# Re-placing the low-part subtraction of the normalised activations within the first group's Vector block loop, with a matching Tensor-engine wait in the router

A Trainium2 kernel in raw Bass, reviewed for correctness before it was run.

## The reference

~~~python
import numpy as np
import jax
import jax.numpy as jnp
def _softmax(x, axis=-1):
    return jax.nn.softmax(x, axis=axis)
def _gelu(x):
    return jax.nn.gelu(x, approximate=True)
def _silu(x):
    return jax.nn.silu(x)
def _sigmoid(x):
    return jax.nn.sigmoid(x)
def _layernorm(x, axis=-1, eps=1e-05):
    m = jnp.mean(x, axis=axis, keepdims=True)
    v = jnp.var(x, axis=axis, keepdims=True)
    return (x - m) / jnp.sqrt(v + eps)
def _scatter_add(tgt, idx, src, axis=0):
    return tgt.at[idx].add(src)
def _segment_sum(src, seg, n):
    return jax.ops.segment_sum(src, seg, n)
kernel_name = 'mk_xattn_ffn_d1_seqx_r8_4abb95'
def setup_inputs(seed: int=0):
    np.random.seed(seed)
    _w = jnp.asarray
    def _rec_inputs():
        import jax
        import jax.numpy as jnp
        _rk = jax.random.key(seed)
        x = 0.0003765 + 1 * jax.random.normal(jax.random.fold_in(_rk, 1), (8, 128, 256), jnp.float32)
        _lenS = 128 - jax.random.randint(jax.random.fold_in(_rk, 7), (8,), 0, max(1, 128 // 4) + 1, jnp.int32)
        _lenS2 = 128 - jax.random.randint(jax.random.fold_in(_rk, 8), (8,), 0, max(1, 128 // 4) + 1, jnp.int32)
        _ctx_2048P = jax.random.normal(jax.random.fold_in(_rk, 11), (8, 16, 256), jnp.float32)
        _ctx_2048c = jax.random.dirichlet(jax.random.fold_in(_rk, 511), 0.3 * jnp.ones((16,), jnp.float32), (8, 128))
        _ctx_2048t = jnp.einsum('bsk,bkd->bsd', _ctx_2048c, _ctx_2048P)
        _ctx_2048t = _ctx_2048t * jax.lax.rsqrt(jnp.mean(jnp.square(_ctx_2048t)) + 1e-12) * 0.953939
        ctx_2048 = -0.000292821 + 1.00034 * (_ctx_2048t + 0.3 * jax.random.normal(jax.random.fold_in(_rk, 611), (8, 128, 256), jnp.float32))
        return (x, ctx_2048)
    x, ctx_2048 = _rec_inputs()
    def _L0_xattn_setup():
        import jax, jax.numpy as jnp
        import numpy as np
        key = jax.random.key(seed)
        k1, k2, k3, k4, k5 = jax.random.split(key, 5)
        B, D_MODEL, L = (2, 128, 256)
        HEAD_DIM = 8
        H = D_MODEL // HEAD_DIM
        return {'k': jax.random.normal(k1, (B, D_MODEL, L), dtype=jnp.float32), 'v': jax.random.normal(k2, (B, D_MODEL, L), dtype=jnp.float32), 'q': jax.random.normal(k3, (B, D_MODEL, L), dtype=jnp.float32), 'ssm_kernel': jax.random.normal(k4, (H, L), dtype=jnp.float32), 'D': jax.random.normal(k5, (H,), dtype=jnp.float32), 'head_dim': HEAD_DIM}
    _L0_xattn_all = _L0_xattn_setup()
    _L0_xattn_in = {k: v for k, v in _L0_xattn_all.items() if k in ('ssm_kernel', 'D')}
    del _L0_xattn_all
    def _L0_ffn_setup():
        import jax, jax.numpy as jnp
        import numpy as np
        H, F, E, K = (256, 128, 16, 4)
        ROUTED_SCALE = 1.0
        key = jax.random.key(seed)
        ks = jax.random.split(key, 9)
        s = 0.02
        return {'x': jax.random.normal(ks[0], (4, 64, H), jnp.float32), 'router_w': jax.random.normal(ks[1], (E, H), jnp.float32) * s, 'router_bias': jnp.zeros((E,), jnp.float32), 'expert_gate_w': jax.random.normal(ks[2], (E, F, H), jnp.float32) * s, 'expert_up_w': jax.random.normal(ks[3], (E, F, H), jnp.float32) * s, 'expert_down_w': jax.random.normal(ks[4], (E, H, F), jnp.float32) * s, 'shared_gate_w': jax.random.normal(ks[5], (F, H), jnp.float32) * s, 'shared_up_w': jax.random.normal(ks[6], (F, H), jnp.float32) * s, 'shared_down_w': jax.random.normal(ks[7], (H, F), jnp.float32) * s}
    _L0_ffn_all = _L0_ffn_setup()
    _L0_ffn_in = {k: v for k, v in _L0_ffn_all.items() if k in ('router_w', 'router_bias', 'expert_gate_w', 'expert_up_w', 'expert_down_w', 'shared_gate_w', 'shared_up_w', 'shared_down_w')}
    del _L0_ffn_all
    return {'x': x, 'ctx_2048': ctx_2048, 'L0_xattn_ssm_kernel': _L0_xattn_in['ssm_kernel'], 'L0_xattn_D': _L0_xattn_in['D'], 'L0_ffn_router_w': _L0_ffn_in['router_w'], 'L0_ffn_router_bias': _L0_ffn_in['router_bias'], 'L0_ffn_expert_gate_w': _L0_ffn_in['expert_gate_w'], 'L0_ffn_expert_up_w': _L0_ffn_in['expert_up_w'], 'L0_ffn_expert_down_w': _L0_ffn_in['expert_down_w'], 'L0_ffn_shared_gate_w': _L0_ffn_in['shared_gate_w'], 'L0_ffn_shared_up_w': _L0_ffn_in['shared_up_w'], 'L0_ffn_shared_down_w': _L0_ffn_in['shared_down_w']}
def reference(x, ctx_2048, L0_xattn_ssm_kernel, L0_xattn_D, L0_ffn_router_w, L0_ffn_router_bias, L0_ffn_expert_gate_w, L0_ffn_expert_up_w, L0_ffn_expert_down_w, L0_ffn_shared_gate_w, L0_ffn_shared_up_w, L0_ffn_shared_down_w):
    import jax
    import jax.numpy as jnp
    def _L0_xattn_ref(k, v, q, ssm_kernel, D, head_dim):
        import jax, jax.numpy as jnp
        import numpy as np
        B, HD, L = k.shape
        H = HD // head_dim
        fft_size = 2 * L
        k_ = k.reshape(B, H, head_dim, L)
        v_ = v.reshape(B, H, head_dim, L)
        q_ = q.reshape(B, H, head_dim, L)
        kv = jnp.einsum('bhil,bhjl->bijhl', k_, v_)
        kv_f = jnp.fft.rfft(kv, n=fft_size)
        kernel_f = jnp.fft.rfft(ssm_kernel, n=fft_size)
        y = jnp.fft.irfft(kv_f * kernel_f, n=fft_size)[..., :L]
        out = y + kv * D[None, None, None, :, None]
        out = jnp.einsum('bijhl,bhil->bjhl', out, q_)
        out = jnp.transpose(out, (0, 2, 1, 3)).reshape(B, H * head_dim, L)
        return out.astype(k.dtype)
    def _L0_ffn_ref(x, router_w, router_bias, expert_gate_w, expert_up_w, expert_down_w, shared_gate_w, shared_up_w, shared_down_w):
        import jax, jax.numpy as jnp
        import numpy as np
        H, F, E, K = (256, 128, 16, 4)
        ROUTED_SCALE = 1.0
        orig_shape = x.shape
        h = x.reshape(-1, orig_shape[-1])
        T = h.shape[0]
        logits = h @ router_w.T
        scores = jax.nn.sigmoid(logits)
        choice = scores + router_bias[None, :]
        _, topk_idx = jax.lax.top_k(choice, K)
        topk_w = jnp.take_along_axis(scores, topk_idx, axis=1)
        topk_w = topk_w / (topk_w.sum(-1, keepdims=True) + 1e-20)
        topk_w = topk_w * ROUTED_SCALE
        comb = jnp.zeros((T, E), h.dtype).at[jnp.arange(T)[:, None], topk_idx].set(topk_w)
        g = jnp.einsum('th,efh->tef', h, expert_gate_w)
        u = jnp.einsum('th,efh->tef', h, expert_up_w)
        a = jax.nn.silu(g) * u
        routed = jnp.einsum('tef,te,ehf->th', a, comb, expert_down_w)
        shared = jax.nn.silu(h @ shared_gate_w.T) * (h @ shared_up_w.T) @ shared_down_w.T
        return (routed + shared).reshape(orig_shape)
    x = x + _L0_xattn_ref(ctx_2048, ctx_2048, _layernorm(x, axis=-1), L0_xattn_ssm_kernel, L0_xattn_D, 8)
    x = x + _L0_ffn_ref(_layernorm(x, axis=-1), L0_ffn_router_w, L0_ffn_router_bias, L0_ffn_expert_gate_w, L0_ffn_expert_up_w, L0_ffn_expert_down_w, L0_ffn_shared_gate_w, L0_ffn_shared_up_w, L0_ffn_shared_down_w)
    return x
_drawn_inputs = setup_inputs
def setup_inputs(seed=0):
    import zlib
    import numpy as np
    out = dict(_drawn_inputs(seed))
    spreads = {'L0_ffn_router_bias': (0.0, 0.8)}
    factors = {'L0_ffn_router_w': 8.0,
     'L0_ffn_expert_gate_w': 8.0,
     'L0_ffn_expert_up_w': 8.0,
     'L0_ffn_expert_down_w': 8.0,
     'L0_ffn_shared_gate_w': 8.0,
     'L0_ffn_shared_up_w': 8.0,
     'L0_ffn_shared_down_w': 8.0}
    for name, (base, spread) in spreads.items():
        noise = np.random.default_rng([zlib.crc32(name.encode()), seed]).standard_normal(out[name].shape)
        drawn = base * np.exp(spread * noise) if base else spread * noise
        out[name] = jnp.asarray(drawn.astype(out[name].dtype))
    for name, factor in factors.items():
        out[name] = (out[name] * factor).astype(out[name].dtype)
    return out
~~~

## The kernel before

This version passed the check below.

Parts that the change does not touch are left out, as marked.

~~~python
from contextlib import ExitStack
import concourse.bass as bass
from concourse import mybir
from concourse.alu_op_type import AluOpType as ALU
F32 = mybir.dt.float32
F32R = mybir.dt.float32r
ACT = mybir.ActivationFunctionType
AX_X = mybir.AxisListType.X
P = 128
B = 8
L = 256
CH = L // P
HEADS = 16
HD = 8
PAIRS = HD * (HD + 1) // 2
E = 16
TOPK = 4
F = 128
WE = 6 * P
GU = 4 * P
GROUPS = [4, 4]
NG = len(GROUPS)
NBM = max(GROUPS)
B0 = [sum(GROUPS[:g]) for g in range(NG)]
STEPS = E + 1
HB = 4
BLOCKS = HEADS // HB
POOL_TERMS = 3
WARM_UP = 37
KVJ = 2
KV0 = 4
BC = HB * HD
ROWS = (STEPS - 2) // 3
LOOP_E = 3
AFTER = 2 + LOOP_E * BLOCKS
RING = 3
NTM = NBM * P
TOKEN_HALVES = (slice(0, NTM // 2), slice(NTM // 2, NTM))
R_LAST = (NG * STEPS - 1) % RING
EPS = 1e-5
SENT = -3.0e38
TAKEN = -1.0e38
SCW = E + TOPK
PAIR_AT = [sum(HD - e for e in range(d)) for d in range(HD)]
def build(nc, kpad, dskip, d_rows, ctx_t, x_nat, x_t, w_all, router_t, bias_rows, out_t):
    with ExitStack() as ctx:
        def sb(name, shape, dt=F32):
            return ctx.enter_context(nc.sbuf_tensor(name, shape, dt))
        def sem(name):
            return ctx.enter_context(nc.semaphore(name))
# ... lines 51 to 57 left out
        W = NBM * CH * PAIRS
        ZW = NBM * CH * BC
        kv = sb("kv", [P, 2, HB, W])
        Y = sb("Y", [P, 2, HB, W])
        Z = sb("Z", [P, 2, HD, ZW])
# ... lines 63 to 100 left out
        acc = [ctx.enter_context(nc.psum_tensor(f"acc{c}", [P, 512], F32)) for c in range(CH)]
        G = ctx.enter_context(nc.psum_tensor("G", [P, 512], F32))
        U = ctx.enter_context(nc.psum_tensor("U", [P, 512], F32))
        CB = ctx.enter_context(nc.psum_tensor("CB", [P, 512], F32))
        C = [ctx.enter_context(nc.psum_tensor(f"C{i}", [P, 512], F32)) for i in range(3)]
        cw_dram = nc.dram_tensor("combine_rows", (NG, E, NTM), F32, kind="Internal")
        toep_dram = nc.dram_tensor("toep_rows", (HEADS, P + L), F32, kind="Internal")
# ... lines 108 to 215 left out
        TERMS = [(d, d, 0, d) for d in range(HD)] + [(d, HD - d, d, 0) for d in range(1, HD)]
# ... lines 217 to 464 left out
            act.wait_ge(s_ctx[1], 16)
            squares(1, 0, 0)
            act.wait_ge(s_terms, 2)
            act.wait_ge(s_pterms, 1)
            evacuate(0, 3, 1, conv_bank, 0, 2)
            norm_block(0)
            x1_block(1)
            evacuate(0, 3, 1, conv_bank, 2)
            h_hi_block(0)
            act.wait_ge(s_w[0], 16)
            gate_up_hi(0, 0)
            down_hi(0, 0)
            norm_block(1)
            x1_block(2)
            h_hi_block(1)
            act.wait_ge(s_terms, 3)
            act.wait_ge(s_pterms, 2)
            evacuate(1, 0, 0, idle_bank, 0, 2)
            norm_block(2)
            evacuate(1, 0, 0, idle_bank, 2)
            h_hi_block(2)
            act.wait_ge(s_w[1], 16)
            gate_up_hi(1, 1)
            norm_block(3)
            h_hi_block(3)
            scores(0)
            for g in range(NG):
                n0 = g * STEPS
                nxt = g + 1 < NG
                silu(g, n0)
                gate_up_hi((n0 + 2) % RING, 2)
                down_hi((n0 + 1) % RING, 1)
                act_hi(g, n0, n0 % RING)
                silu(g, n0 + 1, routed_bank(g))
                combine_in_place(g)
                if g == 0:
                    act.wait_ge(s_w[2], 16)
                    act.wait_ge(s_toep, 16)
                def turn(k, conv):
                    for j in range(LOOP_E):
                        n = n0 + 2 + j
                        silu(g, k * LOOP_E + n)
                        gate_up_hi((n + 2) % RING, k * LOOP_E + (4 + j))
                        down_hi((n + 1) % RING, k * LOOP_E + (3 + j))
                        if conv and j == 2:
                            act.wait_ge(s_terms, k + (BLOCKS * (g + 1) + 1))
                            evacuate(g + 1, k + 1, 0, conv_bank)
                        act_hi(g, k * LOOP_E + n, n % RING)
                        if conv and j == 0:
                            nc.scalar.copy(toep_w[:, :, :].rearrange("p h l -> p (h l)"),
                                           toep[:, bass.ds(k * HB * L + HB * L, HB * L)]).then_inc(s_tw, 1)
                gate_up_hi((n0 + 3) % RING, 3)
                down_hi((n0 + 2) % RING, 2)
                act_hi(g, n0 + 1, (n0 + 1) % RING)
                with act.Fori(0, BLOCKS - 1) as k:
                    turn(k, nxt)
                turn(BLOCKS - 1, False)
                for s in range(AFTER, STEPS):
                    n = n0 + s
                    silu(g, n)
                    if s + 2 < STEPS or nxt:
                        gate_up_hi((n + 2) % RING, (s + 2) % STEPS)
                    if s + 1 < STEPS or nxt:
                        down_hi((n + 1) % RING, (s + 1) % STEPS)
                    if s + 1 < STEPS or nxt:
                        act_hi(g, n, n % RING)
                    if nxt and s == 14:
                        normalise(6, lambda b: hn[:, b, :], x1_row)
                    if nxt and s == 15:
                        act.wait_ge(s_htp, BLOCKS + 1)
                        nc.scalar.copy(hhi[:, 1, 0, :], C[2][:, :]).then_inc(s_hh, 1)
                        nc.scalar.copy(hhi[:, 1, 1, :], C[0][:, :]).then_inc(s_hh, 1)
                if nxt:
                    scores(g + 1)
            for i, t in enumerate(TOKEN_HALVES):
                act.wait_ge(s_a_last, i + 1)
                nc.scalar.copy(ahi[:, R_LAST, t], av[:, R_LAST, t]).then_inc(s_ah_last, 1)
        @block.vector
        def _(dve):
            tt = nc.vector.tensor_tensor
            chain = [0]
            def link(ins):
                chain[0] += 1
                ins.then_inc(s_chain, 1)
                dve.wait_ge(s_chain, chain[0])
            def statistics(i, rows):
                c, n = lncols(i)
                for b in range(n):
                    ins = nc.vector.bn_stats(stats[:, b, :], rows(b))
                link(ins)
                for b in range(n):
                    ins = nc.vector.bn_aggr(mv[:, c + b, :], stats[:, b, :])
                link(ins)
                nc.vector.tensor_scalar(veps[:, c:c + n], mv[:, c:c + n, 1], EPS, None,
                                        ALU.add).then_inc(s_var, 1)
            def did(ins):
                chain[0] += 1
                ins.then_inc(s_chain, 1)
                return chain[0]
            def norm_bias(i):
                dve.wait_ge(s_rstd, i + 1)
                c, n = lncols(i)
                nc.vector.scalar_tensor_tensor(out=nbias[:, c:c + n], in0=mv[:, c:c + n, 0], scalar=-1.0,
                                               in1=rstd[:, c:c + n], op0=ALU.mult, op1=ALU.mult).then_inc(s_nb, 1)
            def add_to_x(g, k, buf):
                z = Z[:, buf, 0, :].rearrange("p (b c n) -> p b c n", c=CH, n=BC)
                if g == 0:
                    x = x1_first[:, k].rearrange("p c (b n) -> p c b n", n=BC)
                    z = z.rearrange("p b c n -> p c b n")
                else:
                    x = x1T[:, gsl(g), bass.ds(k * BC, BC)].rearrange("p (b c) n -> p b c n", c=CH)
                tt(x, x, z, ALU.add).then_inc(s_x1, 1)
            def first_terms(k):
                dve.wait_ge(s_y, HB * (k + 1))
                if k >= 2:
                    dve.wait_ge(s_xsum, k - 1)
                if k == 0:
                    ins = terms(tt, 0, k, k % 2, 0, len(TERMS))
                else:
                    terms(tt, 0, k, k % 2, 0, HD)
                    ins = terms(tt, 0, k, k % 2, HD + POOL_TERMS, len(TERMS))
                ins.then_inc(s_terms, 1)
            def first_block(k):
                z = Z[:, k % 2]
                c, _ = lncols(2 + k - 1)
                if k < BLOCKS:
                    first_terms(k)
                if k >= 1:
                    dve.wait_ge(s_xn, k)
                    seen = did(nc.vector.bn_stats(stats[:, 0, :], xn_bank(k - 1)[:, 0:L]))
                if 2 <= k < BLOCKS:
                    h_lo_block(k - 2)
                if k >= 1:
                    dve.wait_ge(s_chain, seen)
                    seen = did(nc.vector.bn_aggr(mv[:, c, :], stats[:, 0, :]))
                if k < BLOCKS:
                    dve.wait_ge(s_terms, k + 1)
                    if k == 0:
                        four = did(tt(z[:, 0:4, :], z[:, 0:4, :], z[:, 4:8, :], ALU.add))
                    else:
                        dve.wait_ge(s_pterms, k)
                        four = did(tt(z[:, 2:4, :], z[:, 2:4, :], z[:, 6:8, :], ALU.add))
                if k >= 1:
                    dve.wait_ge(s_chain, seen)
                    nc.vector.tensor_scalar(veps[:, c:c + 1], mv[:, c:c + 1, 1], EPS, None, ALU.add).then_inc(s_var, 1)
                if k < BLOCKS:
                    if k >= 1:
                        dve.wait_ge(s_zp, k)
                    dve.wait_ge(s_chain, four)
                    tt(z[:, 0:2, :], z[:, 0:2, :], z[:, 2:4, :], ALU.add).then_inc(s_two, 1)
                if k == BLOCKS:
                    h_lo_block(k - 2)
                if k >= 1:
                    norm_bias(2 + k - 1)
                if k == BLOCKS - 1:
                    dve.wait_ge(s_two, BLOCKS)
                    link(tt(z[:, 0, :], z[:, 0, :], z[:, 1, :], ALU.add))
                    add_to_x(0, k, k % 2)
            def next_terms(g, k, first, last):
                return terms(tt, g, k, 0, first, last)
            def next_sums(g, k):
                z = Z[:, 0]
                for i, half in enumerate((4, 2, 1)):
                    if i == 0:
                        dve.wait_ge(s_terms, k + (BLOCKS * g + 1))
                    else:
                        dve.wait_ge(s_sum, 3 * k + (3 * BLOCKS * (g - 1) + i))
                    tt(z[:, 0:half, :], z[:, 0:half, :], z[:, half:2 * half, :], ALU.add).then_inc(s_sum, 1)
                dve.wait_ge(s_sum, 3 * k + (3 * BLOCKS * (g - 1) + 3))
                add_to_x(g, k, 0)
            def down_lo(n, r, s):
                dve.wait_ge(s_wdh, n + 1)
                tt(wlo[:, r, GU:WE], wcols(s, GU, WE - GU), whi[:, r, GU:WE].bitcast(F32),
                   ALU.subtract).then_inc(s_wdl, 1)
            def activations(g, n, r, at, uses=None, last=False, up_bank=U):
                nt = GROUPS[g] * P
                dve.wait_ge(s_silu, n + 1)
                gate = sg
                if at is not None:
                    if uses is None:
                        dve.wait_ge(s_spr, g + 1)
                        weights = CB[:, 0:nt]
                    else:
                        dve.wait_ge(s_cw[r], uses)
                        weights = cw_all(r)[:, 0:nt]
                    tt(tw[:, 0:nt], sg[:, 0:nt], weights, ALU.mult).then_inc(s_t, 1)
                    dve.wait_ge(s_t, at + 1)
                    gate = tw
                dve.wait_ge(s_u, n + 1)
                if last:
                    for t in TOKEN_HALVES:
                        tt(av[:, r, t], gate[:, t], up_bank[:, t], ALU.mult).then_inc(s_a_last, 1)
                else:
                    tt(av[:, r, 0:nt], gate[:, 0:nt], up_bank[:, 0:nt], ALU.mult).then_inc(s_a, 1)
            def loaded(g, s):
                return 16 * (ROWS * g + (s - 2) // RING + 1)
            def h_lo_block(k):
                dve.wait_ge(s_hh, k + 1)
                tt(hlo[:, 0, :, k * P:(k + 1) * P], acc[k % 2][:, 0:L].rearrange("p (c n) -> p c n", c=CH),
                   hhi[:, 0, :, k * P:(k + 1) * P].bitcast(F32), ALU.subtract).then_inc(s_hl, 1)
            def sum_logits(g, bank):
                dve.wait_ge(s_lg, g + 1)
                parts = bank[:, 0:NBM * 2 * E].rearrange("p (b i e) -> p b i e", i=2, e=E)
                link(nc.vector.tensor_copy(logits[:, :, :], parts[:, :, 0, :]))
                tt(logits[:, :, :], logits[:, :, :], parts[:, :, 1, :], ALU.add).then_inc(s_lsum, 1)
            def combine(g):
                n = GROUPS[g]
                dve.wait_ge(s_sc, g + 1)
                dve.wait_ge(s_cinit, 2)
                link(tt(choice[:, 0:n, 0:E], score[:, 0:n, :],
                        bias[:, :].unsqueeze(1).to_broadcast([P, n, E]), ALU.add))
                for b in range(n):
                    ins = nc.vector.max(top[:, b, :], choice[:, b, 0:E])
                link(ins)
                link(nc.vector.memset(top[:, 0:n, TOPK:8], SENT))
                for b in range(n):
                    ins = nc.vector.match_replace(out=left[:, b, :], in_to_replace=top[:, b, :],
                                                  in_values=choice[:, b, :], imm_value=TAKEN)
                link(ins)
                link(tt(chosen[:, 0:n, :], choice[:, 0:n, 0:E], left[:, 0:n, 0:E], ALU.not_equal))
                link(tt(wts[:, 0:n, :], score[:, 0:n, :], chosen[:, 0:n, :], ALU.mult))
                summed = did(nc.vector.tensor_reduce(tot[:, 0:n], wts[:, 0:n, :], AX_X, ALU.add))
                activations(g, g * STEPS, g * STEPS % RING, None)
                dve.wait_ge(s_chain, summed)
                link(nc.vector.tensor_scalar(tot[:, 0:n], tot[:, 0:n], 1e-20, None, ALU.add))
                link(nc.vector.reciprocal(tinv[:, 0:n], tot[:, 0:n]))
                inverse = tinv[:, 0:n].unsqueeze(2).to_broadcast([P, n, E])
                whole = comb[:, 0:n, CW0:CW0 + E].bitcast(F32)
                tt(whole, wts[:, 0:n, :], inverse, ALU.mult)
                link(tt(comb[:, 0:n, 0:E], wts[:, 0:n, :], inverse, ALU.mult))
                tt(comb[:, 0:n, E:2 * E], whole, comb[:, 0:n, 0:E].bitcast(F32),
                   ALU.subtract).then_inc(s_cx, 1)
            def result(g):
                for c in range(CH):
                    dve.wait_ge(s_acc, CH * g + c + 1)
                    if g == 0:
                        x = x1_first[:, :, c, :]
                        y = acc[c][:, :].rearrange("p (k n) -> p k n", k=BLOCKS)
                    else:
                        x = x1T[:, gsl(g), :].rearrange("p (b c) n -> p c b n", c=CH)[:, c]
                        y = acc[c][:, :].rearrange("p (b n) -> p b n", n=P)
                    tt(x, y, x, ALU.add).then_inc(s_res, 1)
            nc.vector.memset(comb[:, :, :].bitcast(F32), 0.0).then_inc(s_cinit, 1)
            nc.vector.memset(choice[:, :, :], SENT).then_inc(s_cinit, 1)
            dve.wait_ge(s_x[0], 16)
            statistics(0, lambda b: xnat[:, b, :])
            dve.wait_ge(s_dcol, 16)
            dve.wait_ge(s_const, 1)
            tt(d_diag, flip[:, :].unsqueeze(1).to_broadcast([P, HB, P]),
               dcol[:, 0:HB].unsqueeze(2).to_broadcast([P, HB, P]), ALU.mult).then_inc(s_ddiag, 1)
            dve.wait_ge(s_ctx[0], 16)
            x = ctxT[:, gsl(0), 0:BC].rearrange("p c (h i) -> p h c i", i=HD)
            dst = kv[:, 0, :, :].rearrange("p h (c n) -> p h c n", n=PAIRS)
            for d in range(1, KV0):
                ins = tt(dst[:, :, :, PAIR_AT[d]:PAIR_AT[d] + HD - d], x[:, :, :, 0:HD - d], x[:, :, :, d:HD], ALU.mult)
                if d == 1:
                    dve.wait_ge(s_k, 32)
                    tt(krow[:, P:P + 1], krow[:, P:P + 1], drow[:, :], ALU.add).then_inc(s_kd, 1)
                    norm_bias(0)
            ins.then_inc(s_kv0, 1)
            dve.wait_ge(s_toep0, 16)
            dve.wait_ge(s_ddiag, 1)
            tt(toep_h[:, 0:HB, 0:P], toep_h[:, 0:HB, 0:P], d_diag, ALU.add).then_inc(s_tdiag, 1)
            dve.wait_ge(s_x[1], 16)
            statistics(1, lambda b: xnat[:, NBM + b, :])
            dve.wait_ge(s_rhi, 1)
            tt(router_w[:, :, E:2 * E], rraw[:, :].rearrange("p (c e) -> p c e", c=CH),
               router_w[:, :, 0:E].bitcast(F32), ALU.subtract).then_inc(s_rlo, 1)
            dve.wait_ge(s_qtp, 2)
            nc.vector.tensor_copy(query_half(0, 1), acc[1][:, :]).then_inc(s_q1, 1)
            norm_bias(1)
            dve.wait_ge(s_q1, 1)
            dve.wait_ge(s_q, 1)
            dve.wait_ge(s_xT[0], 16)
            for k in range(BLOCKS + 1):
                first_block(k)
            dve.wait_ge(s_w[0], 16)
            down_lo(0, 0, 0)
            dve.wait_ge(s_bias, 16)
            dve.wait_ge(s_const, 3)
            nc.vector.tensor_copy(sel[:, :], selcol[:, 0:1].to_broadcast([P, P])).then_inc(s_sel, 1)
            h_lo_block(BLOCKS - 1)
            combine(0)
            for g in range(NG):
                n0 = g * STEPS
                nxt = g + 1 < NG
                down_lo(n0 + 1, (n0 + 1) % RING, 1)
                if g:
                    result(g - 1)
# ... lines 754 to 796 left out
        def _(pe):
# ... lines 798 to 833 left out
                mm(out, ident[:, :], z[1], start=False, stop=True).then_inc(s_xsum, 1)
            def x1_rows_block(k):
                if k < BLOCKS - 1:
                    pe.wait_ge(s_x1f, k + 1)
                else:
                    pe.wait_ge(s_x1, 1)
                for c in range(CH):
                    ins = nc.tensor.transpose(xn_bank(k)[:, c * P:(c + 1) * P], x1_first[:, k, c, :], ident[:, :])
                ins.then_inc(s_xn, 1)
            def h_block(k):
                pe.wait_ge(s_norm, k + 1)
                if k == 0:
                    pe.wait_ge(s_q, NG)
                if k >= 2:
                    pe.wait_ge(s_hl, k - 1)
                for c in range(CH):
                    ins = nc.tensor.transpose(acc[k % 2][:, c * P:(c + 1) * P], hn[:, 0, c * P:(c + 1) * P],
                                              ident[:, :])
                ins.then_inc(s_htp, 1)
            def product3(out, whi_, wlo_, xhi, xlo, start, stop):
                mm(out, whi_, xhi, start=start, stop=False, skip_group_check=True)
                mm(out, whi_, xlo, start=False, stop=False, skip_group_check=True)
                return mm(out, wlo_, xhi, start=False, stop=stop, skip_group_check=True)
            def router_first(b, lo_count=None):
                out = C[0][:, b * E:(b + 1) * E]
                for c in range(CH):
                    h = hhi[:, 0, c, b * P:(b + 1) * P]
                    mm(out, h, router_w[:, c, 0:E], start=(c == 0), stop=False)
                    mm(out, h, router_w[:, c, E:2 * E], start=False, stop=False)
                if lo_count is not None:
                    pe.wait_ge(s_hl, lo_count)
                for c in range(CH):
                    ins = mm(out, hlo[:, 0, c, b * P:(b + 1) * P], router_w[:, c, 0:E], start=False,
                             stop=(c == CH - 1))
                return ins
            def router(g, b, bank):
                at = b * 2 * E
                for c in range(CH):
                    h1, h2 = (t[:, g % 2, c, b * P:(b + 1) * P] for t in (hhi, hlo))
                    mm(bank[:, at:at + 2 * E], h1, router_w[:, c, :], start=(c == 0), stop=False,
                       skip_group_check=True)
                    ins = mm(bank[:, at:at + E], h2, router_w[:, c, 0:E], start=False, stop=(c == CH - 1),
                             skip_group_check=True)
                return ins
            def combine_turned(g):
                pe.wait_ge(s_cx, g + 1)
                for b in range(GROUPS[g]):
                    ins = nc.tensor.transpose(C[2][:, b * P:(b + 1) * P], comb[:, b, :].bitcast(F32), ident[:, :])
                ins.then_inc(s_ctp, 1)
            def spread(g):
                pe.wait_ge(s_comb, g + 1)
                pe.wait_ge(s_sel, 1)
                if g:
                    pe.wait_ge(s_t, (g - 1) * E + 1)
                mm(CB[:, 0:GROUPS[g] * P], sel[:, :], combT[:, 0:GROUPS[g] * P], start=True,
                   stop=True).then_inc(s_spr, 1)
            def hidden(g, r, half, out, t=slice(0, NTM)):
                for c in range(CH):
                    at = (2 * half + c) * P
                    ins = product3(out[:, t], whi[:, r, at:at + P], wlo[:, r, at:at + P],
                                   hhi[:, g % 2, c, t], hlo[:, g % 2, c, t], c == 0, c == CH - 1)
                return ins
            def gate(g, n, r, bank=G):
                pe.wait_ge(s_wgl, n + 1)
                hidden(g, r, 0, bank).then_inc(s_g, 1)
            def up(g, r, bank=U):
                hidden(g, r, 1, bank).then_inc(s_u, 1)
            def down(g, n, r, first=False, last=False, with_spread=False):
                nt = GROUPS[g] * P
                pe.wait_ge(s_ah, n + 1)
                pe.wait_ge(s_wdl, n + 1)
                chunk = [slice(GU + c * P, GU + (c + 1) * P) for c in range(CH)]
                for c in range(CH):
                    mm(acc[c][:, 0:nt], whi[:, r, chunk[c]], ahi[:, r, 0:nt], start=first, stop=False,
                       skip_group_check=True)
                    mm(acc[c][:, 0:nt], wlo[:, r, chunk[c]], ahi[:, r, 0:nt], start=False, stop=False,
                       skip_group_check=True)
                if with_spread:
                    spread(g)
                pe.wait_ge(s_al, n + 1)
                for c in range(CH):
                    ins = mm(acc[c][:, 0:nt], whi[:, r, chunk[c]], alo[:, r, 0:nt], start=False, stop=last,
                             skip_group_check=True)
                    if last:
                        ins.then_inc(s_acc, 1)
            def down_last():
                def part(c, w, x, t, stop=False):
                    return mm(acc[c][:, t], w[:, R_LAST, GU + c * P:GU + (c + 1) * P], x[:, R_LAST, t], start=False,
                              stop=stop, skip_group_check=True)
                pe.wait_ge(s_wdl, NG * STEPS)
                for i, t in enumerate(TOKEN_HALVES):
                    pe.wait_ge(s_ah_last, i + 1)
                    part(0, whi, ahi, t)
                    part(0, wlo, ahi, t)
                    part(1, whi, ahi, t)
                pe.wait_ge(s_al_last, len(TOKEN_HALVES))
                every = slice(0, NTM)
                part(0, whi, alo, every, stop=True).then_inc(s_acc, 1)
                part(1, wlo, ahi, every)
                part(1, whi, alo, every, stop=True).then_inc(s_acc, 1)
            pe.wait_ge(s_const, 3)
            keep_busy(WARM_UP, acc[1])
            queries(0, 0)
            pe.wait_ge(s_kv0, 1)
            pe.wait_ge(s_tdiag, 1)
            convolve_first(0, 0, 2)
            queries(0, 1)
            convolve_first(0, 2)
            pe.wait_ge(s_toep1, 16)
            convolve_first(1)
            queries(1, 0)
            queries(1, 1)
            pe.wait_ge(s_toep, 16)
            convolve_first(2, 0, 2)
            sum_block(0)
            convolve_first(2, 2, 3)
            x1_rows_block(0)
            convolve_first(2, 3)
            convolve_first(3, 0, 2)
            sum_block(1)
            convolve_first(3, 2, 3)
            x1_rows_block(1)
            convolve_first(3, 3)
            h_block(0)
            pe.wait_ge(s_y, HB * BLOCKS)
            keep_busy(18, CB)
            sum_block(2)
            h_block(1)
            x1_rows_block(2)
            pe.wait_ge(s_rlo, 1)
            router_first(0)
            pe.wait_ge(s_kv, BLOCKS + 1)
            pe.wait_ge(s_sq, BLOCKS + 1)
            pe.wait_ge(s_norm, 2)
            for h in range(HB):
                if h >= 2:
                    pe.wait_ge(s_y, HB * BLOCKS + h - 1)
                convolve(1, h, 0, idle_bank(h), toep_h[:, h, :])
            x1_rows_block(3)
            h_block(2)
            pe.wait_ge(s_hl, 2)
            router_first(1)
            half_a, half_b = TOKEN_HALVES
            pe.wait_ge(s_wgl, 1)
            hidden(0, 0, 0, G, half_a)
            pe.wait_ge(s_y, HB * BLOCKS + HB)
            hidden(0, 0, 1, U, half_a)
            keep_busy(3, CB)
            h_block(3)
            pe.wait_ge(s_hl, 3)
            router_first(2)
            keep_busy(3, CB)
            pe.wait_ge(s_hh, BLOCKS)
            router_first(3, BLOCKS).then_inc(s_lg, 1)
            hidden(0, 0, 0, G, half_b).then_inc(s_g, 1)
            hidden(0, 0, 1, U, half_b).then_inc(s_u, 1)
            for g in range(NG):
                n0 = g * STEPS
                nxt = g + 1 < NG
                if g:
                    pe.wait_ge(s_silu, n0)
                    gate(g, n0, n0 % RING)
                    pe.wait_ge(s_a, n0)
                    up(g, n0 % RING)
                    down(g - 1, n0 - 1, (n0 - 1) % RING, last=True)
                if g:
                    pe.wait_ge(s_silu, n0 + 1)
                gate(g, n0 + 1, (n0 + 1) % RING, routed_bank(g))
                if g:
                    combine_turned(g)
                    pe.wait_ge(s_a, n0 + 1)
                else:
                    pe.wait_ge(s_sc, 1)
                up(g, (n0 + 1) % RING, routed_up_bank(g))
                if g == 0:
                    combine_turned(g)
                    down(g, n0, n0 % RING, first=True, with_spread=True)
                if g:
                    spread(g)
                    pe.wait_ge(s_res, CH * g)
                    down(g, n0, n0 % RING, first=True)
                def turn(k, conv):
                    for j in range(LOOP_E):
                        n = n0 + 2 + j
                        pe.wait_ge(s_silu, k * LOOP_E + n)
                        gate(g, k * LOOP_E + n, n % RING)
                        if conv and j == 2:
                            pe.wait_ge(s_kv, k + (BLOCKS * (g + 1) + 2))
                            pe.wait_ge(s_tw, k + 1)
                            for h in range(HB):
                                convolve(g + 1, h, 0, conv_bank(h), toep_w[:, h, :])
                        pe.wait_ge(s_a, k * LOOP_E + n)
                        up(g, n % RING)
                        down(g, k * LOOP_E + (n - 1), (n - 1) % RING)
                with pe.Fori(0, BLOCKS - 1) as k:
                    turn(k, nxt)
                turn(BLOCKS - 1, False)
                for s in range(AFTER, STEPS):
                    n = n0 + s
                    pe.wait_ge(s_silu, n)
                    gate(g, n, n % RING)
                    if nxt and s == 14:
                        pe.wait_ge(s_x1, 1 + BLOCKS)
                        for b in range(NBM):
                            for c in range(CH):
                                ins = nc.tensor.transpose(x1_row(b)[:, c * P:(c + 1) * P],
                                                          x1T[:, (B0[1] + b) * CH + c, :], ident[:, :])
                        ins.then_inc(s_xn, 1)
                    pe.wait_ge(s_a, n)
                    up(g, n % RING)
                    down(g, n - 1, (n - 1) % RING)
                    if nxt and s == 15:
                        pe.wait_ge(s_norm, BLOCKS + 1)
                        for c, dst in enumerate((C[2], C[0])):
                            for b in range(NBM):
                                ins = nc.tensor.transpose(dst[:, b * P:(b + 1) * P], hn[:, b, c * P:(c + 1) * P],
                                                          ident[:, :])
                        ins.then_inc(s_htp, 1)
                if nxt:
                    pe.wait_ge(s_hl, BLOCKS + 1)
                    for b in range(NBM):
                        ins = router(g + 1, b, C[1])
                    ins.then_inc(s_lg, 1)
            down_last()
def kernel(x, ctx_2048, L0_xattn_ssm_kernel, L0_xattn_D, L0_ffn_router_w, L0_ffn_router_bias,
           L0_ffn_expert_gate_w, L0_ffn_expert_up_w, L0_ffn_expert_down_w, L0_ffn_shared_gate_w,
           L0_ffn_shared_up_w, L0_ffn_shared_down_w):
    import numpy as np
    import concourse.bacc as bacc
    from concourse.bass_utils import run_bass_kernel_spmd
    def positions_first(a):
        return np.ascontiguousarray(np.asarray(a).reshape(B, P, CH, P).transpose(3, 0, 2, 1).reshape(P, B * CH, P))
    def tokens_first(a):
        a = np.asarray(a)
        first = a[:NBM].reshape(NBM, BLOCKS, BC, CH, P).transpose(4, 1, 3, 0, 2).reshape(P, NBM * CH, P)
        second = a[NBM:].reshape(NBM, P, CH, P).transpose(3, 0, 2, 1).reshape(P, NBM * CH, P)
        return np.ascontiguousarray(np.concatenate([first, second], 1))
    def with_shared(shared, experts):
        return np.concatenate([np.asarray(shared)[None], np.asarray(experts)], 0)
    def in_first(w):
        return w.reshape(STEPS, F, CH, P).transpose(3, 0, 2, 1).reshape(P, STEPS, CH * F)
    xs = np.asarray(x)
    gate = in_first(with_shared(L0_ffn_shared_gate_w, L0_ffn_expert_gate_w))
    up = in_first(with_shared(L0_ffn_shared_up_w, L0_ffn_expert_up_w))
    down = with_shared(L0_ffn_shared_down_w, L0_ffn_expert_down_w).transpose(2, 0, 1)
    ker = np.asarray(L0_xattn_ssm_kernel)
    arrays = {
        "kernel_rows": np.ascontiguousarray(np.concatenate([np.zeros((HEADS, P), ker.dtype), ker], 1)),
        "d_skip": np.ascontiguousarray(np.asarray(L0_xattn_D).reshape(HEADS, 1)),
        "d_rows": np.ascontiguousarray(np.broadcast_to(np.asarray(L0_xattn_D), (P, HEADS))),
        "ctx_t": np.ascontiguousarray(positions_first(ctx_2048)[::-1]),
        "x_nat": np.ascontiguousarray(xs),
        "x_t": tokens_first(xs),
        "w_all": np.ascontiguousarray(np.concatenate([gate, up, down], 2).reshape(P, STEPS * WE)),
        "router_t": np.ascontiguousarray(
            np.asarray(L0_ffn_router_w).reshape(E, CH, P).transpose(2, 1, 0).reshape(P, CH * E)),
        "bias_rows": np.ascontiguousarray(np.broadcast_to(np.asarray(L0_ffn_router_bias), (P, E))),
    }
    nc = bacc.Bacc("TRN2", target_bir_lowering=False, num_devices=1)
    args = [nc.dram_tensor(name, a.shape, mybir.dt.from_np(a.dtype), kind="ExternalInput").ap()
            for name, a in arrays.items()]
    out = nc.dram_tensor("out_t", (P, B * CH, P), F32, kind="ExternalOutput").ap()
# ... lines 1096 to 1102 left out
~~~

## The change

The Vector engine subtracts the rounded high part of each transposed, normalised block of group 0 to get a low remainder, using `h_lo_block`. This version takes that subtraction out from between `bn_stats` and `bn_aggr`, so that statistics, tree sums and `norm_bias` for the next block reach the other engines sooner. For block 0 the subtraction runs after `norm_bias` at trip 2, and for block 1 after the final sum into x at trip 3. The router's first product now waits explicitly for the low part of block 0.

~~~diff
--- before.py
+++ after.py
@@ -591,10 +591,8 @@
                     first_terms(k)
                 if k >= 1:
                     dve.wait_ge(s_xn, k)
                     seen = did(nc.vector.bn_stats(stats[:, 0, :], xn_bank(k - 1)[:, 0:L]))
-                if 2 <= k < BLOCKS:
-                    h_lo_block(k - 2)
                 if k >= 1:
                     dve.wait_ge(s_chain, seen)
                     seen = did(nc.vector.bn_aggr(mv[:, c, :], stats[:, 0, :]))
                 if k < BLOCKS:
@@ -615,12 +613,15 @@
                 if k == BLOCKS:
                     h_lo_block(k - 2)
                 if k >= 1:
                     norm_bias(2 + k - 1)
+                if 2 <= k < BLOCKS - 1:
+                    h_lo_block(k - 2)
                 if k == BLOCKS - 1:
                     dve.wait_ge(s_two, BLOCKS)
                     link(tt(z[:, 0, :], z[:, 0, :], z[:, 1, :], ALU.add))
                     add_to_x(0, k, k % 2)
+                    h_lo_block(k - 2)
             def next_terms(g, k, first, last):
                 return terms(tt, g, k, 0, first, last)
             def next_sums(g, k):
                 z = Z[:, 0]
@@ -960,9 +961,9 @@
             sum_block(2)
             h_block(1)
             x1_rows_block(2)
             pe.wait_ge(s_rlo, 1)
-            router_first(0)
+            router_first(0, 1)
             pe.wait_ge(s_kv, BLOCKS + 1)
             pe.wait_ge(s_sq, BLOCKS + 1)
             pe.wait_ge(s_norm, 2)
             for h in range(HB):
~~~

## The check

The check is the build for the chip, then a run in the instruction-level simulator with its race detector on. The run must end, and the outputs must be finite and agree with the reference within bounds. The ways it can end:

A. it passes
B. a data race: two accesses to the same memory (SBUF, PSUM or DRAM) that nothing orders, a PSUM bank conflict among them
C. a semaphore race: a wait that different increments can meet, or an increment or clear that is not ordered with a wait and can change what the wait sees
D. deadlock or hang: instructions wait on each other for ever, whether the build finds the cycle, the simulator stops, or the run times out
E. NaN or inf turns up in an output or on the way
F. wrong values: finite, but they differ from the reference by more than the check allows
G. a read of memory that was never written or still holds another tile's data, or an access out of bounds
H. the build refuses the kernel: no space, an operand or instruction that the hardware rules do not allow, or a check of the builder such as low-precision accumulation
I. the chip stops the program with an error

## The review, before the run

**Calls and counts.** `BLOCKS` is 4, so `first_block` runs for k = 0..4. The condition `2 <= k < BLOCKS - 1` is true only at k = 2 and gives `h_lo_block(0)`. The k = 3 branch gives `h_lo_block(1)`, k = 4 still gives `h_lo_block(2)`, and `h_lo_block(BLOCKS - 1)` follows the loop. Each block is done once and in order, so `s_hl` still counts 1, 2, 3, 4 from one engine.

**Lost transitive order for `hlo` block 0.** Formerly `h_lo_block(0)` preceded the third `s_two` increment, and `sum_block(2)` stands ahead of the router on PE. The subtraction now follows that increment. `router_first(0, 1)` replaces the edge: `pe.wait_ge(s_hl, lo_count)` stands before the products that read `hlo`.

**`hhi` block 0.** The high-part products run before that wait. They are still covered. `h_block(1)` waits `s_norm` for 2, and ACT issues `h_hi_block(0)` before `norm_block(1)`. `x1_rows_block(2)`, waiting `s_x1f` for 3, gives a second edge from ACT.

**Other `hlo` readers.** `router_first(1)` and both half_a `hidden` calls stand behind `pe.wait_ge(s_hl, 2)`. `router_first(2)` stands behind 3. The half_b calls follow `router_first(3, BLOCKS)`.

**PSUM banks `acc[0]` and `acc[1]`.** They are now read later. The next writers are `h_block(2)` and `h_block(3)`, which wait `s_hl` for 1 and 2 through `pe.wait_ge(s_hl, k - 1)`. ACT's reads come first through `s_hh`.

`idle_bank` and `xn_bank` are defined in lines left out.
- The `convolve(1, ...)` calls stand after `router_first(0, 1)`, so even a shared `acc[0]` would be free. Nothing in the old code ordered them after `h_lo_block(1)`, so `acc[1]` could not have been an idle bank.
- `x1_rows_block(0)` and `sum_block(0)` run before the `s_q` wait in `h_block(0)` that frees `acc` from the queries, so they do not appear to use `acc`.
- An alias of `xn_bank(3)` with `acc[1]` would now race, because `s_x1` fires before `h_lo_block(1)`. C1 and C2 fit the visible waits, so this is unlikely.

**Deadlock, block 0.** At k = 2, DVE passes `norm_bias(3)`, which needs `s_rstd` at 4. `h_hi_block(0)` on ACT needs nothing that DVE issues from `norm_bias(3)` on, so the wait `s_hh >= 1` closes no cycle. PE reaches `router_first(0, 1)` after `h_block(1)` and `x1_rows_block(2)`. Those need the `norm_bias(3)` and `s_two` results that DVE issues before `h_lo_block(0)`.

**Deadlock, block 1.** At k = 3, `norm_bias(4)` needs `norm_block(2)`. That follows `evacuate(1, 0, 0, idle_bank, 0, 2)`, which needs the convolutions after `router_first(0, 1)`. Those need only `s_hl >= 1`, met at the end of trip 2. `h_lo_block(1)` needs `s_hh >= 2`, and `h_hi_block(1)` precedes `norm_block(2)` on ACT. PE needs `s_hl >= 2` only after `h_block(2)`, whose `s_norm >= 3` depends on `norm_bias(4)`, which precedes `h_lo_block(1)` on DVE.

**`stats` and `s_chain`.** `bn_aggr` still waits `seen` from `bn_stats`. The moved instruction increments only `s_hl`, so the chain numbers are unchanged.

**Accumulation group in C[0].** The new wait lies inside an open group, as it already does in `router_first(3, BLOCKS)`. No other group opens in C[0] meanwhile.

**Shapes and numerics.** Operands, values and summation order are unchanged.

**Least trust.** The bank maps and the ACT helpers are out of sight. An alias of `acc[1]`, or a wait on `s_hl` inside `norm_block`, would break the argument, but the visible waits speak against both.

A 0.93, B 0.03, C 0.005, D 0.02, E 0.002, F 0.005, G 0.005, H 0.002, I 0.001

Forecast: A.

## The result

The version passed the check.

## An earlier try

An earlier version of this change failed with a data race:

~~~text
RaceCondition: Single-core race (core 0)
READ(hlo) without proper synchronization with prior op WRITE(hlo) which is DVE instruction #84, but this READ is only synchronized with DVE instructions through #83.
Prior Instruction I-1077 : DVE TensorTensor wait:S[h_hi]>=1 out=[dt.float32r@hlo_set:[[2048, 128], [512, 2], [1, 128]]] in=[dt.float32@acc0_set:[[512, 128], [1, 256]], dt.float32@hhi_set:[[2048, 128], [512, 2], [1, 128]]] op=AluOpType.subtract  update:S[h_lo]++1
Current Instruction I-1733 :  PE Matmult out=[dt.float32@C0_set:[[512, 128], [1, 16]]] in=[dt.float32r@router_w_set:[[64, 128], [1, 16]], dt.float32r@hlo_set:[[2048, 128], [1, 128]]] start_tensor_calc=False stop_tensor_calc=False tile_size=(128, 128) tile_position=(0, 0) 
~~~

From that version to this one:

~~~diff
--- before.py
+++ after.py
@@ -956,19 +956,19 @@
             x1_rows_block(1)
             convolve_first(3, 3)
             h_block(0)
             pe.wait_ge(s_y, HB * BLOCKS)
             keep_busy(18, CB)
             sum_block(2)
             h_block(1)
             x1_rows_block(2)
             pe.wait_ge(s_rlo, 1)
-            router_first(0)
+            router_first(0, 1)
             pe.wait_ge(s_kv, BLOCKS + 1)
             pe.wait_ge(s_sq, BLOCKS + 1)
             pe.wait_ge(s_norm, 2)
             for h in range(HB):
                 if h >= 2:
                     pe.wait_ge(s_y, HB * BLOCKS + h - 1)
                 convolve(1, h, 0, idle_bank(h), toep_h[:, h, :])
             x1_rows_block(3)
             h_block(2)
~~~

## Which parts matter

Each of these was run through the same check:

- the change without its part at lines 595 to 596 (from `if 2 <= k < BLOCKS:`) of the kernel before: failed with a data race ("RaceCondition: Single-core race (core 0) / READ(hlo) without proper synchronization with prior op WRITE(hlo) which is DVE instruction #85, but this READ is only synchronized with DVE instructions through #84. / Prior Instruction I-1079 : DVE TensorTensor wait:S[h_hi]>=1 out=[dt.float32r@hlo_set:[[2048, 128], [512, 2], [1, 128]]] in=[dt.float32@acc0_set:[[512, 128], [1, 256]], dt.float32@hhi_set:[[2048, 128], [512, 2], [1, 128]]] op=AluOpType.subtract  update:S[h_lo]++1")
- the change without its part at lines 619 to 619 (from `if k == BLOCKS - 1:`) of the kernel before: read memory that it had not written, or went out of bounds ("RuntimeError: Attempt to read data for sbuf tensor hlo (id: 22) accessed memory that's uninitialized")
- the change without its part at lines 623 to 623 (from `def next_terms(g, k, first, last):`) of the kernel before: read memory that it had not written, or went out of bounds ("RuntimeError: Attempt to read data for sbuf tensor hlo (id: 22) accessed memory that's uninitialized")

## Why

**What was at risk.** Block 0's low part is written by `h_lo_block(0)` on DVE and read by the low products of `router_first` on PE. In the kernel before, `router_first(0)` had no wait of its own for `s_hl`. The order came from DVE program order: the write stood ahead of `norm_bias(3)`, and PE reached the router only after work that depended on that instruction.

**The earlier try shows the edge that was lost.** Its report says the write is DVE instruction #84 and the read is covered "through #83". Take four rows for each of the first two statistics and one instruction per term of `terms` (`lncols` and `terms` are left out). Then trip 2 runs: terms 66 to 77, `bn_stats` 78, `bn_aggr` 79, the tree sums and the epsilon add 80 to 82, `norm_bias(3)` 83, `h_lo_block(0)` 84. The numbers agree exactly. PE was covered up to `norm_bias(3)`, most likely through ACT's `norm_block(1)` and `pe.wait_ge(s_norm, k + 1)` in `h_block(1)`. The move put the subtraction one instruction past that edge.

**The repair.** `router_first(0, 1)` makes `pe.wait_ge(s_hl, lo_count)` stand before the products that read `hlo`. This line alone separates the failing try from the passing version.

**Each block must be written exactly once.** The wait counts increments and does not name a block.
- With the old call kept, block 0 is written at 79 and again at 85 by the same count. The first write already meets `s_hl >= 1`, and PE is covered only to `norm_bias(3)`, now 84. That run raced on #85.
- Without the call at trip 2, block 0 is never written. Block 1's increment can then meet the wait for 1.
- Without the call at trip 3, block 1 is never written, and block 2's increment can meet `pe.wait_ge(s_hl, 2)`.

Both of the last two runs stopped on an uninitialised read of `hlo`. Their messages name no instruction, so the exact reader is inferred.

**Places that needed no change.** `acc[0]` and `acc[1]` are read later than before. Their next visible writers, `h_block(2)` and `h_block(3)`, hold on `pe.wait_ge(s_hl, k - 1)`, which follows the subtraction wherever it stands. `router_first(1)` and the half_a products stand behind the explicit wait for 2. The moved call increments only `s_hl`, so the `s_chain` numbers stay right.

**No cycle.** On PE, `h_block(1)`, `x1_rows_block(2)` and then `router_first(0, 1)` stand in that order. On DVE, `norm_bias(3)` precedes `h_lo_block(0)`. PE waits for DVE there, while DVE's subtraction waits on `s_hh`, which ACT presumably gives from `h_hi_block(0)`, whose body is left out.

**Not settled.** The bank maps, the bodies of `norm_block`, `x1_block` and `h_hi_block` and at least part of `sum_block` are left out. Whether the new order is faster was not run.

## On a chip

The simulator pass leaves open whether the new order gains time on a chip; nothing shown times it. The Trainium skill's "PSUM" page says that two engines on one bank and quadrant at once raise an error. In the visible code the later reads of `acc` are kept from the next transposes by `s_hl`; a chip run was not shown.

## The review in hindsight

The forecast was right. The deciding step was "Lost transitive order for `hlo` block 0", which saw that the subtraction had moved past the instructions PE depended on and that `router_first(0, 1)` replaces the edge. The earlier try failed on exactly this place without that argument. The review named the third `s_two` increment as the old edge; the reported #83 points one instruction further, to `norm_bias(3)`. That does not alter the conclusion.

One step of the deadlock argument was not supported by the printed code: "`norm_bias(4)` needs `norm_block(2)`". The printed line only waits on `s_rstd`, and who increments it is left out. If that chain held, leaving out block 0's call should have brought a standstill: PE at `s_hl >= 1`, ACT waiting for the convolutions behind it, and DVE short of `h_lo_block(1)`. The run read uninitialised `hlo` instead, so some link of the chain did not hold; which one cannot be told, since the bodies of `evacuate` and `norm_block` are left out too. The pass shows that no cycle arose in the simulator.

## What to carry to other kernels

When an instruction moves later on one engine, find every reader on other engines that was ordered only through some later instruction of that engine, and give it an explicit wait. Here the subtraction ended one instruction past the covered edge, and without the wait that was a race. When a wait counts increments, check that each producer call runs exactly once and in order: a doubled call let the count be met too early, and a missing call ended in a read of data never written.
